# First version of the four-layer conditional residual chain: polyphase grouped convolution and expert mixing, with hand-written semaphores on five engines

A Trainium2 kernel in raw Bass, reviewed for correctness before it was run.

## The reference

~~~python
import numpy as np
import jax
import jax.numpy as jnp
def _softmax(x, axis=-1):
    return jax.nn.softmax(x, axis=axis)
def _gelu(x):
    return jax.nn.gelu(x, approximate=True)
def _silu(x):
    return jax.nn.silu(x)
def _sigmoid(x):
    return jax.nn.sigmoid(x)
def _layernorm(x, axis=-1, eps=1e-05):
    m = jnp.mean(x, axis=axis, keepdims=True)
    v = jnp.var(x, axis=axis, keepdims=True)
    return (x - m) / jnp.sqrt(v + eps)
def _scatter_add(tgt, idx, src, axis=0):
    return tgt.at[idx].add(src)
def _segment_sum(src, seg, n):
    return jax.ops.segment_sum(src, seg, n)
kernel_name = 'mk_cond_resid_d4_seqx_r2_d6897f'
def setup_inputs(seed: int=0):
    np.random.seed(seed)
    _w = jnp.asarray
    def _rec_inputs():
        import jax
        import jax.numpy as jnp
        _rk = jax.random.key(seed)
        x = -0.000125 + 0.9999 * jax.random.normal(jax.random.fold_in(_rk, 1), (32, 128, 2048), jnp.float32)
        _lenS = 128 - jax.random.randint(jax.random.fold_in(_rk, 7), (32,), 0, max(1, 128 // 4) + 1, jnp.int32)
        _lenS2 = 128 - jax.random.randint(jax.random.fold_in(_rk, 8), (32,), 0, max(1, 128 // 4) + 1, jnp.int32)
        cond_128 = 0.0061147 + 1.02565 * jax.random.normal(jax.random.fold_in(_rk, 11), (32, 128), jnp.float32)
        fside_S_0 = -0.022604 + 0.987366 * jax.random.normal(jax.random.fold_in(_rk, 12), (128,), jnp.float32)
        return (x, cond_128, fside_S_0)
    x, cond_128, fside_S_0 = _rec_inputs()
    def _L0_cond_setup():
        import jax, jax.numpy as jnp
        import numpy as np
        from jax import lax
        N, C_IN, L = (32, 128, 2048)
        C_OUT, K, GROUPS = (128, 9, 4)
        C_DIM, PAD, STRIDE = (128, 4, 1)
        key = jax.random.key(seed)
        k1, k2, k3, k4, k5 = jax.random.split(key, 5)
        x = jax.random.normal(k1, (N, C_IN, L), dtype=jnp.float32)
        c = jax.random.normal(k2, (N, C_DIM), dtype=jnp.float32)
        weight = jax.random.normal(k3, (C_OUT, C_IN // GROUPS, K), dtype=jnp.float32)
        c_weight = jax.random.normal(k4, (C_OUT, C_DIM), dtype=jnp.float32)
        bias = jax.random.normal(k5, (C_OUT,), dtype=jnp.float32)
        return {'x': x, 'c': c, 'weight': weight, 'c_weight': c_weight, 'bias': bias}
    _L0_cond_all = _L0_cond_setup()
    _L0_cond_in = {k: v for k, v in _L0_cond_all.items() if k in ('weight', 'c_weight')}
    del _L0_cond_all
    def _L1_cond_setup():
        import jax, jax.numpy as jnp
        import numpy as np
        K = 8
        T = 1.0
        D_EMBD = 128
        IN_C = 128
        OUT_C = 128
        BS = 32
        H = 2048
        HID = 128
        key = jax.random.key(seed)
        ks = jax.random.split(key, 10)
        s = lambda fan_in: 1.0 / np.sqrt(fan_in)
        return {'x': jax.random.normal(ks[0], (BS, IN_C, H), dtype=jnp.float32), 'embedding': jax.random.normal(ks[1], (BS, D_EMBD), dtype=jnp.float32), 'W0': jax.random.normal(ks[2], (D_EMBD, HID), dtype=jnp.float32) * s(D_EMBD), 'b0': jnp.zeros((HID,), dtype=jnp.float32), 'W1': jax.random.normal(ks[3], (HID, HID), dtype=jnp.float32) * s(HID), 'b1': jnp.zeros((HID,), dtype=jnp.float32), 'W2': jax.random.normal(ks[4], (HID, K), dtype=jnp.float32) * s(HID), 'b2': jnp.zeros((K,), dtype=jnp.float32), 'weight': jax.random.normal(ks[5], (K, OUT_C, IN_C, 1), dtype=jnp.float32) * s(IN_C), 'bias_k': jax.random.normal(ks[6], (K, OUT_C), dtype=jnp.float32) * 0.1}
    _L1_cond_all = _L1_cond_setup()
    _L1_cond_in = {k: v for k, v in _L1_cond_all.items() if k in ('W0', 'b0', 'W1', 'b1', 'W2', 'b2', 'weight', 'bias_k')}
    del _L1_cond_all
    def _L2_cond_setup():
        import jax, jax.numpy as jnp
        import numpy as np
        from jax import lax
        N, C_IN, L = (32, 128, 2048)
        C_OUT, K, GROUPS = (128, 9, 4)
        C_DIM, PAD, STRIDE = (128, 4, 1)
        key = jax.random.key(seed)
        k1, k2, k3, k4, k5 = jax.random.split(key, 5)
        x = jax.random.normal(k1, (N, C_IN, L), dtype=jnp.float32)
        c = jax.random.normal(k2, (N, C_DIM), dtype=jnp.float32)
        weight = jax.random.normal(k3, (C_OUT, C_IN // GROUPS, K), dtype=jnp.float32)
        c_weight = jax.random.normal(k4, (C_OUT, C_DIM), dtype=jnp.float32)
        bias = jax.random.normal(k5, (C_OUT,), dtype=jnp.float32)
        return {'x': x, 'c': c, 'weight': weight, 'c_weight': c_weight, 'bias': bias}
    _L2_cond_all = _L2_cond_setup()
    _L2_cond_in = {k: v for k, v in _L2_cond_all.items() if k in ('weight', 'c_weight')}
    del _L2_cond_all
    def _L3_cond_setup():
        import jax, jax.numpy as jnp
        import numpy as np
        K = 8
        T = 1.0
        D_EMBD = 128
        IN_C = 128
        OUT_C = 128
        BS = 32
        H = 2048
        HID = 128
        key = jax.random.key(seed)
        ks = jax.random.split(key, 10)
        s = lambda fan_in: 1.0 / np.sqrt(fan_in)
        return {'x': jax.random.normal(ks[0], (BS, IN_C, H), dtype=jnp.float32), 'embedding': jax.random.normal(ks[1], (BS, D_EMBD), dtype=jnp.float32), 'W0': jax.random.normal(ks[2], (D_EMBD, HID), dtype=jnp.float32) * s(D_EMBD), 'b0': jnp.zeros((HID,), dtype=jnp.float32), 'W1': jax.random.normal(ks[3], (HID, HID), dtype=jnp.float32) * s(HID), 'b1': jnp.zeros((HID,), dtype=jnp.float32), 'W2': jax.random.normal(ks[4], (HID, K), dtype=jnp.float32) * s(HID), 'b2': jnp.zeros((K,), dtype=jnp.float32), 'weight': jax.random.normal(ks[5], (K, OUT_C, IN_C, 1), dtype=jnp.float32) * s(IN_C), 'bias_k': jax.random.normal(ks[6], (K, OUT_C), dtype=jnp.float32) * 0.1}
    _L3_cond_all = _L3_cond_setup()
    _L3_cond_in = {k: v for k, v in _L3_cond_all.items() if k in ('W0', 'b0', 'W1', 'b1', 'W2', 'b2', 'weight', 'bias_k')}
    del _L3_cond_all
    return {'x': x, 'cond_128': cond_128, 'fside_S_0': fside_S_0, 'L0_cond_weight': _L0_cond_in['weight'], 'L0_cond_c_weight': _L0_cond_in['c_weight'], 'L1_cond_W0': _L1_cond_in['W0'], 'L1_cond_b0': _L1_cond_in['b0'], 'L1_cond_W1': _L1_cond_in['W1'], 'L1_cond_b1': _L1_cond_in['b1'], 'L1_cond_W2': _L1_cond_in['W2'], 'L1_cond_b2': _L1_cond_in['b2'], 'L1_cond_weight': _L1_cond_in['weight'], 'L1_cond_bias_k': _L1_cond_in['bias_k'], 'L2_cond_weight': _L2_cond_in['weight'], 'L2_cond_c_weight': _L2_cond_in['c_weight'], 'L3_cond_W0': _L3_cond_in['W0'], 'L3_cond_b0': _L3_cond_in['b0'], 'L3_cond_W1': _L3_cond_in['W1'], 'L3_cond_b1': _L3_cond_in['b1'], 'L3_cond_W2': _L3_cond_in['W2'], 'L3_cond_b2': _L3_cond_in['b2'], 'L3_cond_weight': _L3_cond_in['weight'], 'L3_cond_bias_k': _L3_cond_in['bias_k']}
def reference(x, cond_128, fside_S_0, L0_cond_weight, L0_cond_c_weight, L1_cond_W0, L1_cond_b0, L1_cond_W1, L1_cond_b1, L1_cond_W2, L1_cond_b2, L1_cond_weight, L1_cond_bias_k, L2_cond_weight, L2_cond_c_weight, L3_cond_W0, L3_cond_b0, L3_cond_W1, L3_cond_b1, L3_cond_W2, L3_cond_b2, L3_cond_weight, L3_cond_bias_k):
    import jax
    import jax.numpy as jnp
    def _L0_cond_ref(x, c, weight, c_weight, bias):
        import jax, jax.numpy as jnp
        import numpy as np
        from jax import lax
        N, C_IN, L = (32, 128, 2048)
        C_OUT, K, GROUPS = (128, 9, 4)
        C_DIM, PAD, STRIDE = (128, 4, 1)
        out = lax.conv_general_dilated(x, weight, window_strides=(STRIDE,), padding=[(PAD, PAD)], dimension_numbers=('NCH', 'OIH', 'NCH'), feature_group_count=GROUPS)
        ctx = jnp.einsum('nd,od->no', c, c_weight)
        out = out + ctx[:, :, None] + bias[None, :, None]
        return out
    def _L1_cond_ref(x, embedding, W0, b0, W1, b1, W2, b2, weight, bias_k):
        import jax, jax.numpy as jnp
        import numpy as np
        K = 8
        T = 1.0
        D_EMBD = 128
        IN_C = 128
        OUT_C = 128
        BS = 32
        H = 2048
        HID = 128
        h = jax.nn.gelu(embedding @ W0 + b0, approximate=False)
        h = jax.nn.gelu(h @ W1 + b1, approximate=False)
        att = jax.nn.softmax((h @ W2 + b2) / T, axis=-1)
        agg_w = jnp.einsum('bk,koi->boi', att, weight[..., 0])
        agg_b = att @ bias_k
        out = jnp.einsum('boi,bih->boh', agg_w, x) + agg_b[:, :, None]
        return out
    def _L2_cond_ref(x, c, weight, c_weight, bias):
        import jax, jax.numpy as jnp
        import numpy as np
        from jax import lax
        N, C_IN, L = (32, 128, 2048)
        C_OUT, K, GROUPS = (128, 9, 4)
        C_DIM, PAD, STRIDE = (128, 4, 1)
        out = lax.conv_general_dilated(x, weight, window_strides=(STRIDE,), padding=[(PAD, PAD)], dimension_numbers=('NCH', 'OIH', 'NCH'), feature_group_count=GROUPS)
        ctx = jnp.einsum('nd,od->no', c, c_weight)
        out = out + ctx[:, :, None] + bias[None, :, None]
        return out
    def _L3_cond_ref(x, embedding, W0, b0, W1, b1, W2, b2, weight, bias_k):
        import jax, jax.numpy as jnp
        import numpy as np
        K = 8
        T = 1.0
        D_EMBD = 128
        IN_C = 128
        OUT_C = 128
        BS = 32
        H = 2048
        HID = 128
        h = jax.nn.gelu(embedding @ W0 + b0, approximate=False)
        h = jax.nn.gelu(h @ W1 + b1, approximate=False)
        att = jax.nn.softmax((h @ W2 + b2) / T, axis=-1)
        agg_w = jnp.einsum('bk,koi->boi', att, weight[..., 0])
        agg_b = att @ bias_k
        out = jnp.einsum('boi,bih->boh', agg_w, x) + agg_b[:, :, None]
        return out
    x = x + _L0_cond_ref(x, cond_128, L0_cond_weight, L0_cond_c_weight, fside_S_0)
    x = x + _L1_cond_ref(x, cond_128, L1_cond_W0, L1_cond_b0, L1_cond_W1, L1_cond_b1, L1_cond_W2, L1_cond_b2, L1_cond_weight, L1_cond_bias_k)
    x = x + _L2_cond_ref(x, cond_128, L2_cond_weight, L2_cond_c_weight, fside_S_0)
    x = x + _L3_cond_ref(x, cond_128, L3_cond_W0, L3_cond_b0, L3_cond_W1, L3_cond_b1, L3_cond_W2, L3_cond_b2, L3_cond_weight, L3_cond_bias_k)
    return x
_drawn_inputs = setup_inputs
def setup_inputs(seed=0):
    import zlib
    import numpy as np
    out = dict(_drawn_inputs(seed))
    spreads = {'L1_cond_b0': (0.0, 0.626),
     'L1_cond_b1': (0.0, 0.441),
     'L1_cond_b2': (0.0, 0.343),
     'L3_cond_b0': (0.0, 0.551),
     'L3_cond_b1': (0.0, 0.358),
     'L3_cond_b2': (0.0, 0.283)}
    factors = {'L1_cond_bias_k': 35.962, 'L3_cond_bias_k': 64.0}
    for name, (base, spread) in spreads.items():
        noise = np.random.default_rng([zlib.crc32(name.encode()), seed]).standard_normal(out[name].shape)
        drawn = base * np.exp(spread * noise) if base else spread * noise
        out[name] = jnp.asarray(drawn.astype(out[name].dtype))
    for name, factor in factors.items():
        out[name] = (out[name] * factor).astype(out[name].dtype)
    return out
~~~

## The kernel

A first version; none has passed the check yet.

The kernel runs two grouped convolutions and two attention-mixed 1x1 convolutions per sample. It splits time into four phases so that each group's nine-tap convolution becomes three matmuls of 128 contraction rows by 32 output columns. The residuals are folded into the weights by adding an identity to the centre Toeplitz block and to each sample's mixed matrix. Samples go in pairs, each owning four PSUM banks. GpSimd builds the mixing matrices, ScalarE and VectorE evacuate PSUM with the bias added, and the sync queue moves data, all ordered by counting semaphores.

~~~python
from contextlib import ExitStack
import concourse.bass as bass
from concourse import mybir
F32 = mybir.dt.float32
ALU = mybir.AluOpType
ACT = mybir.ActivationFunctionType
AX = mybir.AxisListType
P = 128
NB = 32
L = 2048
G = 4
CG = P // G
K = 9
PH = P // CG
N = L // PH
NE = 8
REACH = 3
NS = 2
PAIRS = NB // NS
MOVES = PH * G
def build(nc, t, out):
    ctx = ExitStack()
    with ctx:
        def sb(name, shape, dt=F32):
            return ctx.enter_context(nc.sbuf_tensor(name, shape, dt))
        def sem(name):
            return ctx.enter_context(nc.semaphore(name))
        cond_t = sb("cond_t", [P, NB])
        eye = sb("eye_sb", [P, P])
        fside = sb("fside_sb", [P, 1])
        toep = [sb(f"toep{l}", [P, G, PH, REACH, CG]) for l in range(2)]
        cw_t = [sb(f"cw_t{l}", [P, P]) for l in range(2)]
        w0 = [sb(f"w0_{l}", [P, P]) for l in range(2)]
        w1 = [sb(f"w1_{l}", [P, P]) for l in range(2)]
        w2 = [sb(f"w2_{l}", [P, NE]) for l in range(2)]
        b0 = [sb(f"b0_{l}", [P, 1]) for l in range(2)]
        b1 = [sb(f"b1_{l}", [P, 1]) for l in range(2)]
        b2 = [sb(f"b2_{l}", [NB, NE]) for l in range(2)]
        experts = [sb(f"experts{l}", [P, NE, P]) for l in range(2)]
        bias_k = [sb(f"bias_k{l}", [NE, P]) for l in range(2)]
        hid = [sb(f"hid{l}", [P, 2, NB]) for l in range(2)]
        logit = [sb(f"logit{l}", [NB, NE]) for l in range(2)]
        top = [sb(f"top{l}", [NB, 1]) for l in range(2)]
        expo = [sb(f"expo{l}", [NB, NE]) for l in range(2)]
        total = [sb(f"total{l}", [NB, 1]) for l in range(2)]
        att = [sb(f"att{l}", [NB, NE]) for l in range(2)]
        att_diag = [sb(f"att_diag{l}", [NB, NB, NE]) for l in range(2)]
        att_t = [sb(f"att_t{l}", [NE, NB]) for l in range(2)]
        ones = sb("ones", [NB, P])
        att_all = [sb(f"att_all{l}", [P, NB, NE]) for l in range(2)]
        biases = sb("biases", [P, NB, 3 + G])
        x_in = [sb(f"x_in{s}", [P, L]) for s in range(NS)]
        x_ph = [sb(f"x_ph{s}", [P, PH, N]) for s in range(NS)]
        conv_in = [[sb(f"conv_in{l}_{s}", [P, G, N + 2]) for s in range(NS)] for l in range(2)]
        mix_in = [[sb(f"mix_in{l}_{s}", [P, PH, N]) for s in range(NS)] for l in range(2)]
        y_out = [sb(f"y_out{s}", [P, L]) for s in range(NS)]
        prod = [sb(f"prod{l}", [P, NE, P]) for l in range(2)]
        mat = [[sb(f"mat{l}_{s}", [P, P]) for s in range(NS)] for l in range(2)]
        banks = [ctx.enter_context(nc.psum_tensor(f"bank{i}", [P, N], F32)) for i in range(8)]
        loads = []
        loads.append((cond_t, t["cond_t"]))
        for l in range(2):
            loads += [(w0[l], t[f"w0_{l}"]), (b0[l], t[f"b0_{l}"]), (w1[l], t[f"w1_{l}"]),
                      (b1[l], t[f"b1_{l}"]), (w2[l], t[f"w2_{l}"]), (b2[l], t[f"b2_{l}"]),
                      (bias_k[l], t[f"bias_k{l}"]), (cw_t[l], t[f"cw_t{l}"])]
        loads += [(eye, t["eye"]), (fside, t["fside"])]
        for l in range(2):
            loads += [(toep[l], t[f"toep{l}"]), (experts[l], t[f"experts{l}"])]
        ALL = 16 * len(loads)
        consts = sem("consts")
        x_loaded = [sem(f"x_loaded{s}") for s in range(NS)]
        x_split = sem("x_split")
        x_moved = [sem(f"x_moved{s}") for s in range(NS)]
        conv_done = [sem(f"conv_done{l}") for l in range(2)]
        mix_done = [sem(f"mix_done{l}") for l in range(2)]
        mix_in_ready = [sem(f"mix_in_ready{l}") for l in range(2)]
        conv1_in_ready = sem("conv1_in_ready")
        y_ready = sem("y_ready")
        y_stored = [sem(f"y_stored{s}") for s in range(NS)]
        mat_ready = [sem(f"mat_ready{l}") for l in range(2)]
        pool_step = sem("pool_step")
        dve_step = sem("dve_step")
        act_step = sem("act_step")
        s_z = sem("mlp_product")
        s_h = sem("hidden_ready")
        s_att = sem("att_stage")
        s_pe = sem("setup_product")
        setup_dve = sem("setup_dve")
        def sample(i, s):
            return i * NS + s
        def bias(b, col):
            return biases[:, bass.ds(b, 1), col:col + 1].rearrange("p b c -> p (b c)")
        def each_pair(eng, body):
            with eng.Fori(0, PAIRS - 1) as i:
                body(i, False)
            body(PAIRS - 1, True)
        block = ctx.enter_context(nc.Block())
        @block.sync
        def _(sp):
            def load_x(b, s):
                sp.dma_start(x_in[s][:], t["x"][bass.ds(b, 1), :, :].rearrange("b c l -> (b c) l")
                             ).then_inc(x_loaded[s], 16)
            def move_x(i, s, earlier):
                b = sample(i, s)
                sp.wait_ge(x_split, b + 1)
                if earlier:
                    sp.wait_ge(conv_done[0], PH * (b - NS + 1))
                for p in range(PH):
                    for g in range(G):
                        sp.dma_start(conv_in[0][s][CG * p:CG * (p + 1), g, 1:N + 1],
                                     x_ph[s][CG * g:CG * (g + 1), p, :]).then_inc(x_moved[s], 16)
            for s in range(NS):
                load_x(s, s)
            for dst, src in loads:
                sp.dma_start(dst[:], src).then_inc(consts, 16)
            sp.wait_ge(setup_dve, 1)
            for s in range(NS):
                move_x(0, s, False)
            for s in range(NS):
                sp.wait_ge(x_split, s + 1)
                load_x(NS + s, s)
            def pair(i, last):
                if not last:
                    for s in range(NS):
                        move_x(i + 1, s, True)
                for s in range(NS):
                    b = sample(i, s)
                    sp.wait_ge(y_ready, PH * (b + 1))
                    sp.dma_start(out[bass.ds(b, 1), :, :].rearrange("b c l -> (b c) l"), y_out[s][:]
                                 ).then_inc(y_stored[s], 16)
            def body(i, last):
                pair(i, last)
            with sp.Fori(0, PAIRS - 2) as i:
                pair(i, False)
                for s in range(NS):
                    sp.wait_ge(x_split, sample(i + 1, s) + 1)
                    load_x(sample(i + 2, s), s)
            pair(PAIRS - 2, False)
            pair(PAIRS - 1, True)
            for s in range(NS):
                sp.wait_ge(y_stored[s], 16 * PAIRS)
        @block.gpsimd
        def _(pool):
            nc.gpsimd.memset(ones[:], 1.0).then_inc(pool_step, 1)
            pool.wait_ge(s_att, 6)
            pool.wait_ge(consts, ALL)
            STEPS = 4
            def mix_matrix(l, i, s, first):
                b = sample(i, s)
                done = (b * 2 + l) * STEPS + 1
                if not first:
                    pool.wait_ge(mix_done[l], PH * (b - NS + 1))
                weight = att_all[l][:, bass.ds(b, 1), :].rearrange("p b k -> p (b k)").unsqueeze(2).broadcast_to([P, NE, P])
                nc.gpsimd.tensor_tensor(prod[l][:], experts[l][:], weight, ALU.mult).then_inc(pool_step, 1)
                half, n = NE // 2, 1
                while half:
                    pool.wait_ge(pool_step, done + n)
                    nc.gpsimd.tensor_tensor(prod[l][:, 0:half, :], prod[l][:, 0:half, :],
                                            prod[l][:, half:2 * half, :], ALU.add).then_inc(pool_step, 1)
                    half, n = half // 2, n + 1
                pool.wait_ge(pool_step, done + n)
                nc.gpsimd.tensor_tensor(mat[l][s][:], prod[l][:, 0, :], eye[:], ALU.add
                                        ).then_inc(mat_ready[l], 1)
            for s in range(NS):
                for l in range(2):
                    mix_matrix(l, 0, s, True)
            with pool.Fori(1, PAIRS) as i:
                for s in range(NS):
                    for l in range(2):
                        mix_matrix(l, i, s, False)
        @block.scalar
        def _(act):
            def split_x(i, s, earlier):
                b = sample(i, s)
                act.wait_ge(x_loaded[s], 16 * (i + 1))
                if earlier:
                    act.wait_ge(x_moved[s], 16 * MOVES * i)
                nc.scalar.activation(x_ph[s][:], x_in[s][:].rearrange("c (n p) -> c p n", p=PH),
                                     ACT.Copy).then_inc(x_split, 1)
            for s in range(NS):
                split_x(0, s, False)
            act.wait_ge(consts, ALL)
            for l in range(2):
                act.wait_ge(s_z, l + 1)
                nc.scalar.activation(hid[l][:, 0, :], banks[l][:, 0:NB], ACT.Gelu, bias=b0[l][:]).then_inc(s_h, 1)
            for l in range(2):
                act.wait_ge(s_z, l + 3)
                nc.scalar.activation(hid[l][:, 1, :], banks[l][:, NB:2 * NB], ACT.Gelu, bias=b1[l][:]).then_inc(s_h, 1)
            for l in range(2):
                act.wait_ge(s_att, l + 1)
                nc.scalar.activation(expo[l][:], logit[l][:], ACT.Exp, accum_out=total[l][:]).then_inc(act_step, 1)
            def body(i, last):
                for l in range(2):
                    for s in range(NS):
                        b = sample(i, s)
                        for q in range(PH):
                            act.wait_ge(conv_done[l], PH * b + q + 1)
                            nc.scalar.activation(mix_in[l][s][:, q, :], banks[PH * s + q][:], ACT.Identity,
                                                 bias=bias(b, 0 if l == 0 else 1 + G)).then_inc(mix_in_ready[l], 1)
                    if l == 0 and not last:
                        for s in range(NS):
                            split_x(i + 1, s, True)
            act.wait_ge(setup_dve, 2)
            each_pair(act, body)
        @block.vector
        def _(dve):
            count = [0]
            def step(ins):
                count[0] += 1
                ins.then_inc(dve_step, 1)
                dve.wait_ge(dve_step, count[0])
            for l in range(2):
                for s in range(NS):
                    nc.vector.memset(conv_in[l][s][:, :, 0:1], 0.0)
                    last = nc.vector.memset(conv_in[l][s][:, :, N + 1:N + 2], 0.0)
            last.then_inc(setup_dve, 1)
            dve.wait_ge(consts, ALL)
            for l in range(2):
                for g in range(G):
                    own = toep[l][:, g, :, 1, :]
                    step(nc.vector.tensor_tensor(own, own, eye[:].rearrange("p (q i) -> p q i", q=PH), ALU.add))
            for l in range(2):
                dve.wait_ge(s_z, l + 5)
                step(nc.vector.tensor_tensor(logit[l][:], banks[l][0:NB, 128:128 + NE], b2[l][:], ALU.add))
                step(nc.vector.tensor_reduce(top[l][:], logit[l][:], AX.X, ALU.max))
                nc.vector.tensor_scalar(logit[l][:], logit[l][:], top[l][:], None, ALU.subtract).then_inc(s_att, 1)
            for l in range(2):
                dve.wait_ge(act_step, l + 1)
                step(nc.vector.reciprocal(total[l][:], total[l][:]))
                step(nc.vector.tensor_scalar(att[l][:], expo[l][:], total[l][:], None, ALU.mult))
                nc.vector.tensor_tensor(att_diag[l][:], eye[0:NB, 0:NB].unsqueeze(2).broadcast_to([NB, NB, NE]),
                                        att[l][:].unsqueeze(1).broadcast_to([NB, NB, NE]), ALU.mult).then_inc(s_att, 1)
            for l in range(2):
                dve.wait_ge(s_pe, l + 1)
                nc.vector.tensor_copy(att_t[l][:], banks[2 + l][0:NE, 0:NB])
                nc.vector.tensor_copy(att_all[l][:], banks[4 + l][:, 0:NB * NE].rearrange("p (b k) -> p b k", k=NE)
                                      ).then_inc(s_att, 1)
            dve.wait_ge(s_pe, 3)
            for l, col in ((0, 0), (1, 1 + G)):
                nc.vector.tensor_scalar(biases[:, :, col], banks[6][:, NB * l:NB * (l + 1)], fside[:], None, ALU.add)
            dve.wait_ge(s_pe, 4)
            nc.vector.tensor_copy(biases[:, :, 1:1 + G],
                                  banks[7][:, 0:G * NB].rearrange("p (g b) -> p b g", g=G))
            nc.vector.tensor_copy(biases[:, :, 2 + G], banks[7][:, G * NB:(G + 1) * NB]).then_inc(setup_dve, 1)
            dve.wait_ge(setup_dve, 2)
            def body(i, last):
                for s in range(NS):
                    b = sample(i, s)
                    for h in range(G):
                        dve.wait_ge(mix_done[0], G * b + h + 1)
                        nc.vector.tensor_scalar(conv_in[1][s][:, h, 1:N + 1], banks[PH * s + h][:],
                                                bias(b, 1 + h), None, ALU.add).then_inc(conv1_in_ready, 1)
                for s in range(NS):
                    b = sample(i, s)
                    dve.wait_ge(y_stored[s], 16 * i) if not isinstance(i, int) or i else None
                    for q in range(PH):
                        dve.wait_ge(mix_done[1], PH * b + q + 1)
                        nc.vector.tensor_scalar(y_out[s][:].rearrange("c (n p) -> c p n", p=PH)[:, q, :],
                                                banks[PH * s + q][:], bias(b, 2 + G), None, ALU.add
                                                ).then_inc(y_ready, 1)
            body(0, False)
            with dve.Fori(1, PAIRS) as i:
                body(i, False)
        @block.tensor
        def _(pe):
            pe.wait_ge(consts, ALL)
            for l in range(2):
                nc.tensor.matmul(banks[l][:, 0:NB], w0[l][:], cond_t[:], start=True, stop=True).then_inc(s_z, 1)
            for l in range(2):
                pe.wait_ge(s_h, l + 1)
                nc.tensor.matmul(banks[l][:, NB:2 * NB], w1[l][:], hid[l][:, 0, :], start=True, stop=True).then_inc(s_z, 1)
            for l in range(2):
                pe.wait_ge(s_h, l + 3)
                nc.tensor.matmul(banks[l][0:NB, 128:128 + NE], hid[l][:, 1, :], w2[l][:], start=True, stop=True).then_inc(s_z, 1)
            pe.wait_ge(pool_step, 1)
            for l in range(2):
                pe.wait_ge(s_att, l + 3)
                nc.tensor.matmul(banks[2 + l][0:NE, 0:NB], att[l][:], eye[0:NB, 0:NB], start=True, stop=True)
                nc.tensor.matmul(banks[4 + l][:, 0:NB * NE], ones[:], att_diag[l][:].rearrange("p b k -> p (b k)"),
                                 start=True, stop=True).then_inc(s_pe, 1)
            for l in range(2):
                last = nc.tensor.matmul(banks[6][:, NB * l:NB * (l + 1)], cw_t[l][:], cond_t[:], start=True, stop=True)
            last.then_inc(s_pe, 1)
            pe.wait_ge(s_att, 6)
            for h in range(G):
                for p in range(PH):
                    nc.tensor.matmul(banks[7][CG * p:CG * (p + 1), NB * h:NB * (h + 1)],
                                     bias_k[0][:, CG * h:CG * (h + 1)], att_t[0][:], start=True, stop=True,
                                     tile_position=(0, CG * p))
            nc.tensor.matmul(banks[7][:, G * NB:(G + 1) * NB], bias_k[1][:], att_t[1][:], start=True, stop=True
                             ).then_inc(s_pe, 1)
            pe.wait_ge(setup_dve, 2)
            def conv(l, i, s, earlier):
                b = sample(i, s)
                if l == 0:
                    pe.wait_ge(x_moved[s], 16 * MOVES * (i + 1))
                else:
                    pe.wait_ge(conv1_in_ready, G * (b + 1))
                for q in range(PH):
                    bank = banks[PH * s + q]
                    if l == 0 and earlier:
                        pe.wait_ge(y_ready, PH * (b - NS) + q + 1)
                    for m in range(REACH):
                        for g in range(G):
                            last = nc.tensor.matmul(bank[CG * g:CG * (g + 1), :], toep[l][:, g, q, m, :],
                                                    conv_in[l][s][:, g, m:m + N], start=m == 0, stop=m == REACH - 1,
                                                    tile_position=(0, CG * g))
                    last.then_inc(conv_done[l], 1)
            def mix(l, i, s):
                b = sample(i, s)
                pe.wait_ge(mat_ready[l], b + 1)
                pe.wait_ge(mix_in_ready[l], PH * (b + 1))
                for h in range(G):
                    bank = banks[PH * s + h]
                    if l == 0:
                        for p in range(PH):
                            last = nc.tensor.matmul(bank[CG * p:CG * (p + 1), :], mat[0][s][:, CG * h:CG * (h + 1)],
                                                    mix_in[0][s][:, p, :], start=True, stop=True,
                                                    tile_position=(0, CG * p))
                    else:
                        last = nc.tensor.matmul(bank[:], mat[1][s][:], mix_in[1][s][:, h, :], start=True, stop=True)
                    last.then_inc(mix_done[l], 1)
            def body(i, earlier):
                for l in range(2):
                    for s in range(NS):
                        conv(l, i, s, earlier)
                    for s in range(NS):
                        mix(l, i, s)
            body(0, False)
            with pe.Fori(1, PAIRS) as i:
                body(i, True)
def toeplitz(w):
    import numpy as np
    t = np.zeros((PH, CG, G, PH, REACH, CG), w.dtype)
    by_group = w.reshape(G, CG, CG, K)
    for p in range(PH):
        for q in range(PH):
            for m in range(REACH):
                tap = PH * (m - 1) + p - q + K // 2
                if 0 <= tap < K:
                    t[p, :, :, q, m, :] = by_group[:, :, :, tap].transpose(2, 0, 1)
    return t.reshape(P, G, PH, REACH, CG)
def kernel(**inputs):
    import numpy as np
    import concourse.bacc as bacc
    from concourse.bass_utils import run_bass_kernel_spmd
    a = {k: np.asarray(v) for k, v in inputs.items()}
    lay = {"x": a["x"], "cond_t": a["cond_128"].T, "fside": a["fside_S_0"].reshape(P, 1),
           "eye": np.eye(P, dtype=np.float32)}
    for l in range(2):
        conv, mix = f"L{2 * l}_cond_", f"L{2 * l + 1}_cond_"
        lay[f"toep{l}"] = toeplitz(a[conv + "weight"])
        lay[f"cw_t{l}"] = a[conv + "c_weight"].T
        lay[f"w0_{l}"], lay[f"w1_{l}"], lay[f"w2_{l}"] = a[mix + "W0"], a[mix + "W1"], a[mix + "W2"]
        lay[f"b0_{l}"], lay[f"b1_{l}"] = a[mix + "b0"].reshape(P, 1), a[mix + "b1"].reshape(P, 1)
        lay[f"b2_{l}"] = np.broadcast_to(a[mix + "b2"], (NB, NE))
        lay[f"experts{l}"] = a[mix + "weight"][..., 0].transpose(2, 0, 1)
        lay[f"bias_k{l}"] = a[mix + "bias_k"]
    lay = {k: np.ascontiguousarray(v) for k, v in lay.items()}
    nc = bacc.Bacc("TRN2", target_bir_lowering=False, num_devices=1)
    t = {k: nc.dram_tensor(f"in_{k}", v.shape, mybir.dt.from_np(v.dtype), kind="ExternalInput").ap()
         for k, v in lay.items()}
    out = nc.dram_tensor("out", (NB, P, L), F32, kind="ExternalOutput").ap()
    build(nc, t, out)
    r = run_bass_kernel_spmd(nc, [{f"in_{k}": v for k, v in lay.items()}], core_ids=[0])
    return r.results[0]["out"]
~~~

## The check

The check is the build for the chip, then a run in the instruction-level simulator with its race detector on. The run must end, and the outputs must be finite and agree with the reference within bounds. The ways it can end:

A. it passes
B. a data race: two accesses to the same memory (SBUF, PSUM or DRAM) that nothing orders, a PSUM bank conflict among them
C. a semaphore race: a wait that different increments can meet, or an increment or clear that is not ordered with a wait and can change what the wait sees
D. deadlock or hang: instructions wait on each other for ever, whether the build finds the cycle, the simulator stops, or the run times out
E. NaN or inf turns up in an output or on the way
F. wrong values: finite, but they differ from the reference by more than the check allows
G. a read of memory that was never written or still holds another tile's data, or an access out of bounds
H. the build refuses the kernel: no space, an operand or instruction that the hardware rules do not allow, or a check of the builder such as low-precision accumulation
I. the chip stops the program with an error

## The review, before the run

**PSUM banks in the loop.** Slot `s` owns banks `4s..4s+3`.
- conv 0 of a later pair waits `y_ready >= PH*(b-NS)+q+1`, which is VectorE's last read of that same bank.
- mix waits `mix_in_ready[l] >= PH*(b+1)`, so ScalarE has read all four banks.
- conv 1 waits `conv1_in_ready >= G*(b+1)`, so VectorE has read all four.
- Readers wait per bank on `conv_done` or `mix_done`, so an overlapping PE write is in another bank.

**PSUM banks in setup.** The MLP reuses banks 0 and 1 only after `s_h` l+1 and l+3. Banks 2 to 7 each have one writing phase, then a VectorE read. The first conv waits `setup_dve >= 2`, which follows every setup read.

**Accumulation.** For each `q`, the loop runs `m` outside and `g` inside, so four groups are open in one bank at once. Each covers its own 32 partitions. By the Trainium skill's PSUM page, a start clears written bits only on the quadrants it writes, so these groups are independent. Setup matmuls into bank 7 are single-shot, so a later start does not harm earlier data.

**Input path.**
- `x_in[s]` is reloaded after `x_split` covers the previous sample.
- `x_ph[s]` is rewritten after `x_moved[s] >= 256*i`, that is 16 moves of 16 per pair. Moves of pair i+1 need `x_split` of i+1, so no later increment can fill that count.
- `conv_in[0][s]` is overwritten after `conv_done[0] >= PH*(b-NS+1)`.
- The halo columns are memset before `setup_dve` reaches 1, and the moves touch only `1:N+1`.

**Other buffers.**
- `mix_in` and `conv_in[1]` are rewritten only after a PE increment that follows their readers in PE order.
- `y_out` waits `y_stored[s] >= 16*i`, with one store in flight per slot.
- `mat[l][s]` waits `mix_done[l] >= PH*(b-NS+1)`.

**GpSimd counts.** The memset gives 1, and each matrix adds 1 multiply and 3 adds. The base `(b*2+l)*4+1` gives 1, 5, 9, 13, which matches the order of `s` outside and `l` inside. The tree waits for base+1 to base+4 before each dependent step. The final add does not raise `pool_step`, but the other layer's whole waited sequence lies between it and the next write of `prod[l]`.

**VectorE setup.** Every same-engine dependency passes through `step`, or through the wait on `setup_dve >= 2` before `biases` is read. `s_att` runs 1–2, 3–4, 5–6 and its waiters agree.

**Trips and deadlock.** SP runs pairs 0..13, then 14 and 15. Loads reach pair 15 from i=13. ScalarE runs 0..14 then 15; PE, VectorE and GpSimd run 0 then 1..15. ScalarE's split of i+1 needs a load that SP issues after the stores of i-1, which are already forced by then. No cycle found.

**Values.** The tap is `4(m-1)+p-q+4`, and column `m+n` holds phase index `n+m-1`, so all nine taps are covered. The centre block adds identity where p=q and i=j. mix 0 puts group `h`, phase `p` on partitions `32p..`, exactly the layout conv 1 expects; its bias is replicated over `p` in bank 7. The seven bias columns (0, 1..4, 5, 6) are all written and read consistently. `Gelu` matches the exact form, and softmax subtracts its maximum. Everything is fp32.

**Space.** SBUF comes to roughly 156 KiB per partition, and PSUM is exactly eight banks. Each matmul stays within 512 columns.

**Least trust.** `bias(b, col)` passes a register-indexed `[P,1]` operand to `activation` and `tensor_scalar`. The builder must accept that, along with `tile_position` without an explicit tile size for fp32. The tile positions do match the output partitions. Some cross-engine orderings also rely on in-order completion, with only the last instruction signalling, as in the halo memsets and `att_t` before `att_all`. That is sound on FIFO engines.

Chances: A 0.67, B 0.08, C 0.03, D 0.03, E 0.01, F 0.05, G 0.01, H 0.11, I 0.01.

Forecast: A

## The result

The version passed the check.

## Why

The build, the simulation and the race detector raised no objection, and the outputs agreed with the reference. Nothing was run with a line removed, so every broken variant named below is not run.

**Banks shared by four layers.** Slot `s` uses banks `4s` to `4s+3` for both convolutions and both mixes. Each change of writer waits for the last reader. The tightest line is `pe.wait_ge(y_ready, PH * (b - NS) + q + 1)`. For sample 2 and `q = 0` it asks for 1, which is VectorE's read of sample 0 from bank 0. Without the `+ 1` the wait would ask for 0, and the PE write would be unordered against that read.

**Four accumulations open in one bank.** `m` runs outside `g`, so all four groups of a bank are partly accumulated at once. Each writes its own 32 partitions, `bank[CG * g:CG * (g + 1), :]`. A start therefore does not disturb the other groups' written bits, and the results agree with that. Two such groups on different columns of one quadrant would have lost partial sums.

**The DMA counts.** One pair adds 16 moves of 16 to `x_moved[s]`, or 256. The conv asks for `16 * MOVES * (i + 1)`, the full total. Moves of the next pair wait for `x_split`, and that split itself waits for the current 256. No later move can therefore fill a missing part of the count. The constants share one semaphore, but every waiter asks for all 23 loads, `ALL`.

**GpSimd counts.** One multiply and three adds per matrix give `STEPS = 4`, and the memset accounts for the `+ 1`. The bases run 1, 5, 9, 13 in the order of the loops. Without the `+ 1`, every wait would pass one step early.

`prod[l]` deserves a closer look. Its last reader is the final add of sample `b - 1`, which raises only `mat_ready[l]`, and GpSimd never waits on that. The `mix_done` wait reaches only sample `b - 2`. What orders the next multiply is the other layer's waits on later `pool_step` increments, together with in-order completion.

**Trips.** SP runs pairs 0 to 13 in its loop and then 14 and 15. It loads pair `i + 2` in each looped trip, so the last load is pair 15 at `i = 13`. ScalarE leaves out the split in its last pair. One load too few would have left ScalarE waiting on `x_loaded` for ever.

**Values.** `tap = PH * (m - 1) + p - q + K // 2` agrees with the column offset `m:m + N` over data stored in `1:N + 1`. The residual lands on the diagonal of block `m = 1`, where `p = q`. Swapping `p` and `q` in the tap would have given finite wrong values.

**Builder rules.** The pass shows that the builder takes the register-indexed `[P, 1]` bias and the fp32 tile positions. No line of the kernel could have proved that.

The evidence does not settle how much numerical margin remains, nor which of the waits are strictly needed.

## On a chip

The Trainium skill's ScalarE page describes ScalarE's Gelu and Exp tables on the chip as piecewise cubic fits that are not fp32-exact. Several orderings also rest on an engine completing in order with only its last instruction signalling, such as the halo memsets and `att_t` before `att_all`; that is read from the code, and no chip run is shown.

## The review in hindsight

The forecast was right. The deciding step was to tie each buffer's reuse to a numbered wait, above all the per-bank `y_ready` count and the 256 increments of `x_moved` per pair, and then to trace the tap formula against the column offset.

One argument was thinner than it looked. For `prod[l]` the review says that "the other layer's whole waited sequence lies between it and the next write". Those waits do not observe the final add directly; in-order completion on GpSimd supplies the rest. The closing remark on in-order completion names other examples but not this one.

The place it trusted least, the register-indexed bias and the tile positions, was a question for the builder that no line shown could close. Keeping 0.11 on a refusal was reasonable, and the pass answers it.

## What to carry to other kernels

In a kernel with hand-written semaphores, write down for every reused buffer or bank the last reader's increment number and compare it with the next writer's wait, using the first two trips as numbers. Where a last reader signals a semaphore that the next writer never waits on, find what else orders the two: check whether the writer waits on a later instruction of the reader's own engine, so that in-order completion there can close the gap. Where several accumulations, each with its own start, are open at once in one PSUM bank on trn2, check that no two of them share a 32-partition quadrant. Let waits on a DMA semaphore ask for the full total of everything in flight on it.
